# A change to a kernel

A Trainium2 kernel in raw Bass. Each change is traced through the code before it is run; then its result is given, and at the end why.

## The inputs

The reference program's inputs, by name, type and shape:

~~~text
L0_attn_hidden_states: float32 [2, 512, 512]
L0_attn_in_proj_w: float32 [18560, 512]
L0_attn_conv_w: float32 [10240, 1, 4]
L0_attn_conv_b: float32 [10240]
L0_attn_dt_bias: float32 [128]
L0_attn_A_log: float32 [128]
L0_attn_D: float32 [128]
L0_attn_norm_w: float32 [8192]
L0_attn_out_proj_w: float32 [512, 8192]
L0_ffn_base_W: float32 [512, 512]
L0_ffn_gate_W: float32 [28, 512]
L0_ffn_lora_A: float32 [28, 8, 512]
L0_ffn_lora_B: float32 [28, 512, 8]
~~~

## The kernel

This version passes the check below. Parts that the changes do not touch are left out, as marked.

~~~python
from contextlib import ExitStack
import concourse.bass as bass
from concourse import mybir
ALU = mybir.AluOpType
ACT = mybir.ActivationFunctionType
F32 = mybir.dt.float32
F32R = mybir.dt.float32r
BF16 = mybir.dt.bfloat16
U32 = mybir.dt.uint32
P = 128
BATCH = 2
SEQ = 512
HID = 512
HEADS = 128
HEAD_DIM = 64
GROUPS = 8
STATE = 128
D_INNER = HEADS * HEAD_DIM
GROUP_CH = D_INNER // GROUPS
EXPERTS = 28
RANK = 8
SCALING = 16 / RANK
EPS = 1e-5
KT = HID // P
CHUNKS = SEQ // P
STEPS = 2 * CHUNKS
HALF_HEADS = HEADS // GROUPS // 2
HALF_CH = HALF_HEADS * HEAD_DIM
HT = HALF_CH // P
LORA = EXPERTS * RANK
ROUTED = 256
LT = 2
LP = LORA // LT
CUM_ROWS = 3
PAR = 50 + 5 * HT
TILE_STEPS = [[("x1", 2)], [("x1", 3)], [("b", 0)], [("c", 0), ("x0", 0)],
              [("x0", 1)], [("x0", 2), ("x0", 3)], [("x1", 0)], [("x1", 1)]]
LAST_TILE_STEPS = [[("x1", 2)], [("x1", 3)], [], [], [], [], [], []]
FIRST_TILES = [("b", 0), ("c", 0), ("x0", 0), ("x0", 1), ("x0", 2), ("x0", 3), ("x1", 0), ("x1", 1)]
PAR_OF = {("x1", t): 5 * t for t in range(4)} | {("b", 0): 20, ("c", 0): 25} | {
    ("x0", t): 30 + 5 * t for t in range(4)}
PAR_D, PAR_NORM = 50, 50 + 3 * HT
TILES_G = sum(map(len, TILE_STEPS))
TILES_PRO = 1 + len(FIRST_TILES)
TILES_B = TILES_PRO + TILES_G * (GROUPS - 1) + sum(map(len, LAST_TILE_STEPS))
def ring_order(last):
    steps = LAST_TILE_STEPS if last else TILE_STEPS
    order = []
    for s in range(STEPS):
        if not (last and s == STEPS - 1):
            order.append(("gate", s))
        if s >= CHUNKS and not last:
            order.append(("bg", s))
        order += [("tile", s, i) for i in range(len(steps[s]))]
        order.append(("out", s))
    return {k: n for n, k in enumerate(order)}
RING = 3
RING_G = ring_order(False)
RING_LAST = ring_order(True)
HALF_0_TILES = FIRST_TILES.index(("x1", 0))
RING_PRO = {k: n for n, k in enumerate(
    [("dt",)] + [("tile", i) for i in range(HALF_0_TILES)] + [("bg", c) for c in range(CHUNKS)]
    + [("gate",)] + [("tile", i) for i in range(HALF_0_TILES, len(FIRST_TILES))])}
RING_EPI = {("base", c): c for c in range(RING)}
RING_B = len(RING_PRO) + len(RING_G) * (GROUPS - 1) + len(RING_LAST) + len(RING_EPI)
assert len(RING_G) % RING == 0 and TILES_G % 2 == 0
LOADS_B = 1 + 4 * GROUPS - 1 + 2
CREDIT = 2
def layer_kernel(nc, x_in, w_xbc, w_dt, w_gate, w_out, w_base, w_routed, w_lora_b, params,
                 dt_bias, a_log, ident_in, tri_in, rows_rhs_in, rows_lhs_in, expert_ids, out):
    cum_dram = nc.dram_tensor("cum_rows", [HEADS, CUM_ROWS, SEQ], BF16, kind="Internal").ap()
    with ExitStack() as ctx:
        def sb(name, shape, dt=F32):
            return ctx.enter_context(nc.sbuf_tensor(name, shape, dt))
        def ps(name, shape):
            return ctx.enter_context(nc.psum_tensor(name, shape, F32))
        def sem(name):
            return ctx.enter_context(nc.semaphore(name))
# ... lines 79 to 81 left out
        xn_hi = sb("xn_hi", [P, KT, SEQ], F32R)
        xn_lo = sb("xn_lo", [P, KT, SEQ], F32R)
        acc = sb("acc", [P, CHUNKS, HID])
        part = sb("part", [P, CHUNKS, HID])
        x_cm = sb("x_cm", [P, 2, HT, SEQ])
# ... lines 87 to 93 left out
        tile_raw = sb("tile_raw", [P, 2, KT * P])
        tile_hi = sb("tile_hi", [P, 2, KT * P], F32R)
        tile_lo = sb("tile_lo", [P, 2, KT * P], F32R)
        load_raw = sb("load_raw", [P, 4, HID])
# ... lines 98 to 115 left out
        xd = sb("xd", [P, HALF_CH])
# ... lines 117 to 136 left out
        bias = sb("bias", [HEADS, 1])
# ... lines 138 to 155 left out
        ring = ps("ring", [P, RING, 512])
        ps_diff = ps("ps_diff", [P, HALF_HEADS, P])
        ps_x = ps("ps_x", [P, 512])
        ps_y = ps("ps_y", [P, 512])
        ps_s = ps("ps_s", [P, 512])
# ... lines 161 to 165 left out
        x_loaded, cum_stored = sem("x_loaded"), sem("cum_stored")
        par_in, par_done = sem("par_in"), sem("par_done")
        tile_in = [sem("tile_in0"), sem("tile_in1")]
        tile_hi_done, tile_lo_done = sem("tile_hi_done"), sem("tile_lo_done")
        load_in = sem("load_in")
        gate_hi_done, gate_lo_done = sem("gate_hi_done"), sem("gate_lo_done")
# ... lines 172 to 174 left out
        ring_full, ring_free = sem("ring_full"), sem("ring_free")
# ... lines 176 to 189 left out
        var_done, rstd_done = sem("var_done"), sem("rstd_done")
        acc_done = sem("acc_done")
        ln_var, ln_pow, ln_out = sem("ln_var"), sem("ln_pow"), sem("ln_out")
        turned, turned_hi, turned_lo = sem("turned"), sem("turned_hi"), sem("turned_lo")
        dve_link, a_exp = sem("dve_link"), sem("a_exp")
        dt_abs, dt_exp, dt_w, dt_ln, dt_a = (sem(n) for n in ("dt_abs", "dt_exp", "dt_w", "dt_ln", "dt_a"))
        dt_turned = sem("dt_turned")
        cum_ready, cum_exps, cum_sub, cum_split = sem("cum_ready"), sem("cum_exps"), sem("cum_sub"), sem("cum_split")
        acc_zeroed = sem("acc_zeroed")
        routed_ready, base_last = sem("routed_ready"), sem("base_last")
        top_done, prob_exp, hg_done, hg_turned, hgt_done = (
            sem(n) for n in ("top_done", "prob_exp", "hg_done", "hg_turned", "hgt_done"))
        res_in, fin_done, out_stored = sem("res_in"), sem("fin_done"), sem("out_stored")
        def done(b, g, s, back=0):
            return g * STEPS + (CREDIT + b * GROUPS * STEPS + s - back + 1)
        def carried(b, g, s):
            n = 2 * (CHUNKS - 1)
            return g * n + (b * GROUPS * n + (s // CHUNKS) * (CHUNKS - 1) + s % CHUNKS + 1)
        def received(b, g, s):
            return carried(b, g, s - 1)
        def decayed(b, g, s):
            n = 2 * (CHUNKS - 2)
            return g * n + (b * GROUPS * n + (s // CHUNKS) * (CHUNKS - 2) + s % CHUNKS)
        def tile_no(b, g, s, i, last):
            steps = LAST_TILE_STEPS if last else TILE_STEPS
            return g * TILES_G + (b * TILES_B + TILES_PRO + sum(map(len, steps[:s])) + i)
        def tile_slot(b, s, i, last):
            n = tile_no(b, GROUPS - 1 if last else 0, s, i, last)
            return n % 2
        def ring_no(b, g, key, last):
            local = (RING_LAST if last else RING_G)[key]
            return g * len(RING_G) + (b * RING_B + len(RING_PRO) + local)
        def ring_slot(b, key, last):
            return ring_no(b, GROUPS - 1 if last else 0, key, last) % RING
        def first_no(b, i):
            return b * TILES_B + 1 + i
        def ring_pro(b, key):
            return b * RING_B + RING_PRO[key]
        def ring_epi(b, key):
            return (b + 1) * RING_B - len(RING_EPI) + RING_EPI[key]
        def half_no(b, g, h):
            return g * 2 + (b * 2 * GROUPS + h + 1)
        def gate_no(b, g, h):
            return g * 2 + (b * (2 * GROUPS + 2) + h + 1)
        def load_no(b, g, k):
            return g * (16 * 4) + 16 * (b * LOADS_B + 1 + k + 1)
        def par_no(b, g):
            return g + (b * (GROUPS + 1) + 2)
        def bg_no(b, g, c):
            return g * CHUNKS + (b * GROUPS * CHUNKS + c + 1)
        def gate_step(b, g, s):
            return g * STEPS + (b * GROUPS * STEPS + s + 1)
        def chunk(c):
            return slice(c * P, (c + 1) * P)
        def heads(g, s):
            return bass.ds(g * (2 * HALF_HEADS) + (s // CHUNKS) * HALF_HEADS, HALF_HEADS)
        def by_head(ap):
            return ap.rearrange("p (h d) -> p h d", h=HALF_HEADS)
        def over_dim(ap):
            return ap.unsqueeze(2).to_broadcast([P, HALF_HEADS, HEAD_DIM])
        def f(ap):
            return ap.bitcast(F32)
        def cm_of(tile):
            kind, t = tile
            return {"b": b_cm[:, :], "c": c_cm[:, :], "x0": x_cm[:, 0, t, :], "x1": x_cm[:, 1, t, :]}[kind]
        def next_tiles(s, last):
            if s == STEPS - 1:
                return [] if last else TILE_STEPS[0]
            return (LAST_TILE_STEPS if last else TILE_STEPS)[s + 1]
        def is_last(last, s):
            return last and s == STEPS - 1
        def run_groups(eng, body):
            with eng.Fori(0, GROUPS - 1) as g:
                body(g, False)
            body(GROUPS - 1, True)
        block = ctx.enter_context(nc.Block())
        @block.sync
        def _(sp):
# ... lines 268 to 274 left out
            def group_of(tile, g):
                return g if tile in (("x1", 2), ("x1", 3)) else g + 1
            def load_rows(b, g, s):
                sp.wait_ge(diff_done, done(b, g, s, 2))
                hb = g * 2 + s // CHUNKS
                rows = cum_dram[bass.ds(hb * HALF_HEADS, HALF_HEADS)]
                tokens = chunk(s % CHUNKS)
                sp.dma_start(rows_rhs[0:CUM_ROWS, s % 2, :].rearrange("a (q i) -> a q i", i=P),
                             rows.rearrange("q a t -> a q t")[:, :, tokens]).then_inc(rows_in[s % 2], 16)
                sp.dma_start(rows_lhs[CUM_ROWS:CUM_ROWS * (1 + HALF_HEADS), s % 2, :],
                             rows.rearrange("q a t -> (q a) t")[:, tokens]).then_inc(rows_in[s % 2], 16)
            def load_tile(b, tile, n, slot, group):
                kind, t = tile
                row = {"x0": t, "x1": HT + t, "b": 2 * HT, "c": 2 * HT + 1}[kind]
                src = w_xbc[group * (2 * HT + 2) + row] if isinstance(group, int) else \
                    w_xbc[bass.ds(group * (2 * HT + 2) + row, 1)].rearrange("a p n -> (a p) n")
                sp.wait_ge(tile_lo_done, n - 1)
                sp.dma_start(tile_raw[:, slot, :], src).then_inc(tile_in[slot], 16)
            def load(src, split, value):
                sp.wait_ge(split, value)
                sp.dma_start(load_raw[:, :, :].rearrange("p a n -> p (a n)"), src).then_inc(load_in, 16)
            def pick_half(w, g, h):
                if isinstance(g, int):
                    return w[2 * g + h]
                return w[bass.ds(g * 2 + h, 1)].rearrange("a p n -> (a p) n")
            for b in range(BATCH):
                sp.dma_start(par_next[:, :], params[0]).then_inc(par_in, 16)
                n = b * TILES_B
                if b:
                    sp.wait_ge(tile_lo_done, n - 1)
                sp.dma_start(tile_raw[:, n % 2, :], w_dt).then_inc(tile_in[n % 2], 16)
                for i, tile in enumerate(FIRST_TILES):
                    n = first_no(b, i)
                    if n >= 2:
                        load_tile(b, tile, n, n % 2, group_of(tile, -1))
                    else:
                        sp.dma_start(tile_raw[:, n % 2, :], w_xbc[2 * HT]).then_inc(tile_in[n % 2], 16)
                    if i == 0:
                        if b:
                            load(w_gate[0], gate_lo_done, b * (2 * GROUPS + 2))
                        else:
                            sp.dma_start(load_raw[:, :, :].rearrange("p a n -> p (a n)"), w_gate[0]).then_inc(load_in, 16)
                    if i == 2:
                        load(w_out[0], gate_lo_done, gate_no(b, 0, 0))
                        sp.wait_ge(par_done, par_no(b, -1))
                        sp.dma_start(par_next[:, :], params[1]).then_inc(par_in, 16)
                sp.wait_ge(cum_split, b + 1)
                sp.dma_start(cum_dram, cum_parts[:, :, :]).then_inc(cum_stored, 16)
# ... lines 323 to 326 left out
                def body(g, last):
                    for s in range(STEPS):
# ... lines 329 to 333 left out
                        if s == 1:
                            sp.wait_ge(wout_lo_first, half_no(b, g, 0))
                            load(pick_half(w_gate, g, 1), wout_lo_done, half_no(b, g, 0))
                            if not last:
                                sp.wait_ge(par_done, par_no(b, g))
                                sp.dma_start(par_next[:, :], params[bass.ds(g + 2, 1)].rearrange("a p n -> (a p) n")
                                             ).then_inc(par_in, 16)
# ... lines 341 to 351 left out
                run_groups(sp, body)
                sp.wait_ge(gate_lo_done, gate_no(b, GROUPS, 0))
                sp.dma_start(load_raw[:, 0:2, :].rearrange("p a n -> p (a n)"), w_routed).then_inc(load_in, 16)
                sp.wait_ge(y_turned, done(b, GROUPS - 1, STEPS - 1))
                sp.dma_start(x_cm[:, 0, :, :], x_in[b].rearrange("(c p) n -> p c n", p=P)).then_inc(res_in, 16)
                if b < BATCH - 1:
                    sp.wait_ge(acc_done, (b + 1) * GROUPS * CHUNKS)
                    sp.dma_start(part[:, :, :], x_in[b + 1].rearrange("(c p) n -> p c n", p=P)).then_inc(x_loaded, 16)
                for c in range(CHUNKS):
                    sp.wait_ge(fin_done, b * CHUNKS + c + 1)
                    sp.dma_start(out[b, chunk(c), :], x_cm[:, 0, c, :]).then_inc(out_stored, 16)
            sp.wait_ge(out_stored, 16 * BATCH * CHUNKS)
        @block.tensor
        def _(pe):
            def product(dst, pairs_lhs, pairs_rhs, group=False):
                n = len(pairs_lhs)
                for k, ((lh, ll), (rh, rl)) in enumerate(zip(pairs_lhs, pairs_rhs)):
                    nc.tensor.matmul(dst, lh, rh, start=(k == 0), stop=False)
                    nc.tensor.matmul(dst, lh, rl, start=False, stop=False)
                    last = nc.tensor.matmul(dst, ll, rh, start=False, stop=(k == n - 1 and not group))
                return last
            def ring_wait(r):
                if not isinstance(r, int) or r >= RING:
                    pe.wait_ge(ring_free, r - (RING - 1))
            def project_tile(n, slot, r, bank):
                pe.wait_ge(tile_lo_done, n + 1)
                ring_wait(r)
                last = product(ring[:, bank, :],
                               [(tile_hi[:, slot, chunk(k)], tile_lo[:, slot, chunk(k)]) for k in range(KT)],
                               [(xn_hi[:, k, :], xn_lo[:, k, :]) for k in range(KT)])
                last.then_inc(ring_full, 1)
            def gate_product(c, r, bank):
                ring_wait(r)
                product(ring[:, bank, :],
                        [(xn_hi[:, k, chunk(c)], xn_lo[:, k, chunk(c)]) for k in range(KT)],
                        [(wg_hi[:, k, :], wg_lo[:, k, :]) for k in range(KT)]).then_inc(ring_full, 1)
            def out_product(r, bank):
                ring_wait(r)
                product(ring[:, bank, :],
                        [(yt_hi[:, t, :], yt_lo[:, t, :]) for t in range(HT)],
                        [(wo_hi[:, t, :], wo_lo[:, t, :]) for t in range(HT)]).then_inc(ring_full, 1)
            def bg_product(c, r, bank):
                ring_wait(r)
                nc.tensor.transpose(ring[:, bank, 0:P], b_cm[:, chunk(c)], ident[:, :])
                nc.tensor.matmul(ring[:, bank, P:2 * P], b_cm[:, chunk(c)], c_cm[:, chunk(c)],
                                 start=True, stop=True).then_inc(ring_full, 1)
# ... lines 398 to 401 left out
            pe.sem_inc(ydiag_ready, CREDIT)
            pe.sem_inc(y_turned, CREDIT)
            def turn_normed(i, c):
                pe.wait_ge(ln_out, i + 1)
                if i >= 2:
                    pe.wait_ge(turned_lo, i - 1)
                bank = (ps_x, ps_s)[i % 2]
                for k in range(KT):
                    last = nc.tensor.transpose(bank[:, chunk(k)], x_cm[:, 1, c, chunk(k)], ident[:, :])
                last.then_inc(turned, 1)
            for b in range(BATCH):
                for c in range(CHUNKS):
                    turn_normed(2 * CHUNKS * b + c, c)
                pe.wait_ge(turned_lo, 2 * CHUNKS * b + CHUNKS)
                def first_tile(i):
                    n, r = first_no(b, i), ring_pro(b, ("tile", i))
                    project_tile(n, n % 2, r, r % RING)
                n, r = b * TILES_B, ring_pro(b, ("dt",))
                project_tile(n, n % 2, r, r % RING)
                first_tile(0)
                pe.wait_ge(ring_free, r + 1)
                for c in range(CHUNKS):
                    last = nc.tensor.transpose(ps_y[:, chunk(c)], xd[:, chunk(c)], ident[:, :])
                last.then_inc(dt_turned, 1)
                first_tile(1)
                first_tile(2)
                pe.wait_ge(dt_a, b + 1)
                a_all = y_off[:, :]
                nc.tensor.matmul(ps_x[:, :], tri[:, :], a_all, start=True, stop=True)
                nc.tensor.matmul(ps_s[:, :], ones[:, :], a_all, start=True, stop=True)
                for c in range(CHUNKS):
                    last = nc.tensor.matmul(ps_y[:, chunk(c)], a_all[:, chunk(c)], tri[:, :], start=True, stop=True)
                last.then_inc(cum_ready, 1)
                for i in range(3, HALF_0_TILES):
                    first_tile(i)
                for c in range(CHUNKS):
                    if c == 0:
                        pe.wait_ge(conv_done, first_no(b, 1) - b)
                    r = ring_pro(b, ("bg", c))
                    bg_product(c, r, r % RING)
                pe.wait_ge(gate_lo_done, gate_no(b, 0, 0))
                r = ring_pro(b, ("gate",))
                gate_product(0, r, r % RING)
# ... lines 445 to 457 left out
                def carry(g, s):
                    if s % CHUNKS > 0:
                        pe.wait_ge(st_lo_done, carried(b, g, s - 1))
                        product(ps_s[:, :], [(c_hi[:, s % CHUNKS, :], c_lo[:, s % CHUNKS, :])],
                                [(st_hi[:, :], st_lo[:, :])]).then_inc(yoff_ready, 1)
                def open_sum(g, s):
                    pe.wait_ge(dx_done, done(b, g, s))
                    pe.wait_ge(yt_lo_done, done(b, g, s, 1))
                    for t in range(HT):
                        nc.tensor.matmul(ps_y[:, chunk(t)], dx[:, t, :], ident[:, :], is_transpose=True,
                                         start=(t == 0), stop=False, skip_group_check=True)
# ... lines 469 to 532 left out
                def route(c):
                    pe.wait_ge(turned_lo, 2 * CHUNKS * b + CHUNKS + c + 1)
                    if c == 0:
                        pe.wait_ge(gate_lo_done, gate_no(b, GROUPS, 1))
                    product(routed[:, c, :], [(xn_hi[:, k, chunk(c)], xn_lo[:, k, chunk(c)]) for k in range(KT)],
                            [(wo_hi[:, k, 0:ROUTED], wo_lo[:, k, 0:ROUTED]) for k in range(KT)]
                            ).then_inc(routed_ready, 1)
# ... lines 540 to 565 left out
        def _(act):
            def hi_tile(slot, landed):
                act.wait_ge(tile_in[slot], landed)
                nc.scalar.activation(tile_hi[:, slot, :], tile_raw[:, slot, :], ACT.Copy).then_inc(tile_hi_done, 1)
            def hi_load(dst, value, tiles=range(KT), width=HID):
                act.wait_ge(load_in, value)
                for k in tiles:
                    src = load_raw[:, k, :] if width == HID else \
                        load_raw[:, 0:2, :].rearrange("p a n -> p (a n)")[:, k * width:(k + 1) * width]
                    nc.scalar.activation(dst[:, k, 0:width], src, ACT.Copy).then_inc(gate_hi_done, 1)
            def scale_wout(value, norm, tiles=range(HT)):
                act.wait_ge(load_in, value)
                for t in tiles:
                    nc.scalar.activation(load_raw[:, t, :], load_raw[:, t, :], ACT.Copy,
                                         scale=norm[:, t:t + 1]).then_inc(wout_scaled, 1)
            def hi_wout(n, q):
                act.wait_ge(wout_scaled, n * HT)
                nc.scalar.activation(wo_hi[:, 2 * q:2 * q + 2, :], load_raw[:, 2 * q:2 * q + 2, :],
                                     ACT.Copy).then_inc(wout_hi_done, 1)
            def scale_conv(tile, r, bank, buf):
                o = PAR_OF[tile]
                act.wait_ge(ring_full, r + 1)
                nc.scalar.activation(conv[:, buf, :], ring[:, bank, :], ACT.Identity,
                                     bias=par[:, o + 4:o + 5], scale=par[:, o + 3:o + 4]).then_inc(conv_scaled, 1)
            def tanh_conv(r, buf):
                act.wait_ge(ring_free, r + 1)
                nc.scalar.activation(conv_tanh[:, buf, :], conv[:, buf, :], ACT.Tanh).then_inc(conv_tanh_done, 1)
            def tanh_gate(r, bank):
                act.wait_ge(ring_full, r + 1)
                nc.scalar.activation(gate_tanh[:, :], ring[:, bank, :], ACT.Tanh, scale=0.5).then_inc(gate_tanh_done, 1)
            def hi_bg(c, r, bank):
                act.wait_ge(ring_full, r + 1)
                nc.scalar.activation(bt_hi[:, c, :], ring[:, bank, 0:P], ACT.Copy)
                nc.scalar.activation(c_hi[:, c, :], c_cm[:, chunk(c)], ACT.Copy).then_inc(bg_hi_done, 1)
            def hi_turned(i, c):
                act.wait_ge(turned, i + 1)
                nc.scalar.activation(xn_hi[:, :, chunk(c)], (ps_x, ps_s)[i % 2][:, :].rearrange("p (k t) -> p k t", k=KT),
                                     ACT.Copy).then_inc(turned_hi, 1)
            for q in (decay_done, xs_hi_done, mix_hi_done, sq_done, yt_hi_done):
                act.sem_inc(q, CREDIT)
            act.wait_ge(consts_in, 16 * 8)
            nc.scalar.activation(a_b[:, :], alog_b[:, :], ACT.Exp).then_inc(a_exp, 1)
            for b in range(BATCH):
                def first_tile(i):
                    n = first_no(b, i)
                    if i > 0:
                        act.wait_ge(ring_full, ring_pro(b, ("tile", i - 2) if i > 1 else ("dt",)) + 1)
                    elif b:
                        act.wait_ge(conv_done, n - 2 - b + (i == 0))
                    hi_tile(n % 2, 16 * (n // 2 + 1))
                def first_scale(i):
                    n = first_no(b, i)
                    r = ring_pro(b, ("tile", i))
                    if n - 2 - b > 0:
                        act.wait_ge(conv_done, n - 2 - b)
                    scale_conv(FIRST_TILES[i], r, r % RING, n % 2)
                def first_tanh(i):
                    tanh_conv(ring_pro(b, ("tile", i)), first_no(b, i) % 2)
                first_tile(-1)
                first_tile(0)
                hi_load(wg_hi, 16 * (b * LOADS_B + 1))
                for c in range(CHUNKS):
                    hi_turned(2 * CHUNKS * b + c, c)
                r = ring_pro(b, ("dt",))
                act.wait_ge(ring_full, r + 1)
                nc.scalar.activation(xd[:, :], ring[:, r % RING, :], ACT.Identity, bias=bias[:, 0:1]).then_inc(ring_free, 1)
                first_tile(1)
                act.wait_ge(dt_turned, b + 1)
                nc.scalar.activation(y_sum[:, :], ps_y[:, :], ACT.Abs).then_inc(dt_abs, 1)
                act.wait_ge(dt_abs, b + 1)
                nc.scalar.activation(y_sq[:, :], y_sum[:, :], ACT.Exp, scale=-1.0).then_inc(dt_exp, 1)
                act.wait_ge(par_done, par_no(b, -1))
                first_tile(2)
                first_scale(0)
# ... lines 640 to 664 left out
                def split_decay(g, s):
                    act.wait_ge(diff_done, done(b, g, s))
                    act.wait_ge(mix_done, done(b, g, s, 1))
                    nc.scalar.activation(decay[:, :, :], ps_diff[:, :, :], ACT.Abs).then_inc(diff_abs, 1)
                    act.wait_ge(diff_abs, gate_step(b, g, s))
                    nc.scalar.activation(decay[:, :, :], decay[:, :, :], ACT.Exp, scale=-1.0).then_inc(decay_done, 1)
                def hi_xs(g, s):
                    act.wait_ge(xs_done, done(b, g, s))
                    act.wait_ge(ydiag_ready, done(b, g, s, 1))
                    nc.scalar.activation(xs_hi[:, :], xs[:, :], ACT.Copy).then_inc(xs_hi_done, 1)
                def hi_mix(g, s):
                    act.wait_ge(mix_done, done(b, g, s))
                    nc.scalar.activation(mix_hi[:, :, :], mix[:, :, :], ACT.Copy).then_inc(mix_hi_done, 1)
                def hi_xd(g, s):
                    if s % CHUNKS < CHUNKS - 1:
                        act.wait_ge(xd_done, carried(b, g, s))
                        nc.scalar.activation(xd_hi[:, :], xd[:, :], ACT.Copy).then_inc(xd_hi_done, 1)
                def hi_next(g, s, last):
                    for i in range(len(next_tiles(s, last))):
                        slot = tile_slot(b, s + 1, i, last)
                        n0 = tile_no(b, 0, s + 1, i, last)
                        hi_tile(slot, g * (16 * TILES_G // 2) + 16 * (n0 // 2 + 1))
# ... lines 687 to 762 left out
        def _(pool):
            powers = [0]
            def power():
                powers[0] += 1
                pool.wait_ge(ln_var, powers[0])
                nc.gpsimd.tensor_tensor(ln_rstd[:, :], veps[:, :], minus_half[:, :].to_broadcast([P, CHUNKS]),
                                        ALU.pow).then_inc(ln_pow, 1)
            def lo_tile(n, slot):
                pool.wait_ge(tile_hi_done, n + 1)
                nc.gpsimd.tensor_tensor(tile_lo[:, slot, :], tile_raw[:, slot, :], f(tile_hi[:, slot, :]),
                                        ALU.subtract).then_inc(tile_lo_done, 1)
            def lo_load(dst, hi, value, width=HID):
                for k in range(KT):
                    pool.wait_ge(gate_hi_done, value * KT - (KT - 1 - k))
                    src = load_raw[:, k, :] if width == HID else \
                        load_raw[:, 0:2, :].rearrange("p a n -> p (a n)")[:, k * width:(k + 1) * width]
                    last = nc.gpsimd.tensor_tensor(dst[:, k, 0:width], src, f(hi[:, k, 0:width]), ALU.subtract)
                last.then_inc(gate_lo_done, 1)
            def make_dx(which, h, c):
                o = PAR_D + which * HT
                nc.gpsimd.tensor_tensor(dx[:, :, :], x_cm[:, h, :, chunk(c)],
                                        par[:, o:o + HT].unsqueeze(2).to_broadcast([P, HT, P]),
                                        ALU.mult).then_inc(dx_done, 1)
            pool.sem_inc(dx_done, CREDIT)
            pool.sem_inc(xs_lo_done, CREDIT)
            pool.sem_inc(y_done, CREDIT)
            nc.gpsimd.memset(minus_half[:, :], -0.5)
            nc.gpsimd.memset(ones[:, :], 1.0).then_inc(consts_done, 1)
            pool.wait_ge(consts_done, 1)
            for b in range(BATCH):
                for i in range(-1, 1):
                    lo_tile(first_no(b, i), first_no(b, i) % 2)
                power()
                nc.gpsimd.memset(acc[:, :, :], 0.0).then_inc(acc_zeroed, 1)
                lo_load(wg_lo, wg_hi, gate_no(b, 0, 0))
                for i in range(1, len(FIRST_TILES)):
                    lo_tile(first_no(b, i), first_no(b, i) % 2)
                def make_xd(g, s):
                    if s % CHUNKS < CHUNKS - 1:
                        pool.wait_ge(xs_done, done(b, g, s))
                        nc.gpsimd.tensor_tensor(by_head(xd[:, :]), by_head(xs[:, :]),
                                                over_dim(end_dec[:, s % CHUNKS, heads(g, s)]),
                                                ALU.mult).then_inc(xd_done, 1)
                def lo_xs(g, s):
                    pool.wait_ge(xs_hi_done, done(b, g, s))
                    nc.gpsimd.tensor_tensor(xs_lo[:, :], xs[:, :], xs_hi[:, :], ALU.subtract).then_inc(xs_lo_done, 1)
                def lo_xd(g, s):
                    if s % CHUNKS < CHUNKS - 1:
                        pool.wait_ge(xd_hi_done, carried(b, g, s))
                        nc.gpsimd.tensor_tensor(xd_lo[:, :], xd[:, :], f(xd_hi[:, :]),
                                                ALU.subtract).then_inc(xd_lo_done, 1)
                pool.wait_ge(conv_done, first_no(b, HALF_0_TILES - 1) - b)
                make_dx(0, 0, 0)
                pool.wait_ge(cum_exps, 2 * b + 2)
# ... lines 817 to 862 left out
                                                    over_dim(chunk_dec[:, c2, heads(g, s + 1)]),
                                                    ALU.mult).then_inc(state_decayed, 1)
                        for i in range(len(next_tiles(s, last)[:1])):
                            lo_tile(tile_no(b, g, s + 1, i, last), tile_slot(b, s + 1, i, last))
                run_groups(pool, body)
                lo_load(wo_lo, wo_hi, gate_no(b, GROUPS, 1), width=ROUTED)
                for _ in range(3):
                    power()
        @block.vector
        def _(dve):
            links = [0]
            def link(*instructions):
                for ins in instructions:
                    ins.then_inc(dve_link, 1)
                links[0] += len(instructions)
                dve.wait_ge(dve_link, links[0])
            norms = [0]
            def layer_norm(src, ready=None):
                made = []
                for c in range(CHUNKS):
                    if ready:
                        ready(c)
                    made.append(nc.vector.bn_stats(stats[:, c, :], src(c)))
                link(*made)
                link(*[nc.vector.bn_aggr(mv[:, c, :], stats[:, c, :]) for c in range(CHUNKS)])
                nc.vector.tensor_scalar(veps[:, :], mv[:, :, 1], EPS, None, ALU.add).then_inc(ln_var, 1)
                norms[0] += 1
                dve.wait_ge(ln_pow, norms[0])
            def normed(dst, src, c):
                return nc.vector.tensor_scalar(dst, src, mv[:, c, 0:1], ln_rstd[:, c:c + 1], ALU.subtract, ALU.mult)
            def lo_turned(i, c):
                dve.wait_ge(turned_hi, i + 1)
                nc.vector.tensor_tensor(xn_lo[:, :, chunk(c)], (ps_x, ps_s)[i % 2][:, :].rearrange("p (k t) -> p k t", k=KT),
                                        f(xn_hi[:, :, chunk(c)]), ALU.subtract).then_inc(turned_lo, 1)
            def tap_conv(tile, n, b, bank, buf):
                o = PAR_OF[tile]
                dve.wait_ge(conv_scaled, n - b)
                total = conv[:, buf, :]
                for d in (1, 2, 3):
                    if d > 1:
                        dve.wait_ge(conv_tapped, (n - b) * 2 - 2 + d - 1)
                    ins = nc.vector.scalar_tensor_tensor(
                        out=total[:, d:SEQ], in0=ring[:, bank, 0:SEQ - d], scalar=par[:, o + 3 - d:o + 4 - d],
                        in1=total[:, d:SEQ], op0=ALU.mult, op1=ALU.add)
                    ins.then_inc(ring_free if d == 3 else conv_tapped, 1)
            def make_conv(tile, n, b, buf):
                dve.wait_ge(conv_tanh_done, n - b)
                nc.vector.scalar_tensor_tensor(out=cm_of(tile), in0=conv_tanh[:, buf, :], scalar=1.0,
                                               in1=conv[:, buf, :], op0=ALU.add, op1=ALU.mult).then_inc(conv_done, 1)
            def make_gate(slot, bank, value):
                dve.wait_ge(gate_tanh_done, value)
                nc.vector.scalar_tensor_tensor(out=gate[:, slot, :], in0=gate_tanh[:, :], scalar=1.0,
                                               in1=ring[:, bank, :], op0=ALU.add, op1=ALU.mult).then_inc(ring_free, 1)
            def make_bg(c, bank, value):
                dve.wait_ge(bg_hi_done, value)
                nc.vector.tensor_tensor(bt_lo[:, c, :], ring[:, bank, 0:P], f(bt_hi[:, c, :]), ALU.subtract)
                nc.vector.tensor_tensor(gram[:, c, :], ring[:, bank, P:2 * P], tri[:, :], ALU.mult).then_inc(ring_free, 1)
                nc.vector.tensor_tensor(c_lo[:, c, :], c_cm[:, chunk(c)], f(c_hi[:, c, :]),
                                        ALU.subtract).then_inc(bg_lo_done, 1)
            def take_params(b, g):
                dve.wait_ge(par_in, g * 16 + 16 * (b * (GROUPS + 1) + 2))
                if not isinstance(g, int) or g >= 0:
                    dve.wait_ge(dx_done, done(b, g, 0))
                nc.vector.tensor_scalar(par[:, 0:PAR_D], par_next[:, 0:PAR_D], 0.5, None, ALU.mult)
                nc.vector.tensor_copy(par[:, PAR_D:PAR], par_next[:, PAR_D:PAR]).then_inc(par_done, 1)
                dve.wait_ge(par_done, par_no(b, g))
            def take_out(c, half, r, bank):
                dve.wait_ge(ring_full, r + 1)
                if half == 0:
                    nc.vector.tensor_copy(part[:, c, :], ring[:, bank, :]).then_inc(ring_free, 1)
                    return
                nc.vector.tensor_tensor(out_tmp[:, :], ring[:, bank, :], part[:, c, :], ALU.add).then_inc(ring_free, 1)
            def sum_out(c, r, normed):
                dve.wait_ge(rstd_done, normed)
                dve.wait_ge(ring_free, r + 1)
                nc.vector.scalar_tensor_tensor(out=acc[:, c, :], in0=out_tmp[:, :], scalar=rstd[:, c:c + 1],
                                               in1=acc[:, c, :], op0=ALU.mult, op1=ALU.add).then_inc(acc_done, 1)
            for q in (mix_done, mix_lo_done, xs_done, yt_lo_done):
                dve.sem_inc(q, CREDIT)
            dve.wait_ge(consts_in, 16 * 8)
            for slot in range(2):
                nc.vector.tensor_copy(rows_rhs[:, slot, :], decay[:, :, :].rearrange("p h i -> p (h i)"))
                nc.vector.tensor_copy(rows_lhs[:, slot, :], mix[:, 0, :])
            for b in range(BATCH):
                take_params(b, -1)
                dve.wait_ge(x_loaded, 16 * (b + 1))
                layer_norm(lambda c: part[:, c, :])
                for c in range(CHUNKS):
                    normed(x_cm[:, 1, c, :], part[:, c, :], c).then_inc(ln_out, 1)
                for c in range(CHUNKS):
                    lo_turned(2 * CHUNKS * b + c, c)
                def first_tap(i):
                    n, r = first_no(b, i), ring_pro(b, ("tile", i))
                    tap_conv(FIRST_TILES[i], n, b, r % RING, n % 2)
                def first_conv(i):
                    make_conv(FIRST_TILES[i], first_no(b, i), b, first_no(b, i) % 2)
                dve.wait_ge(dt_exp, b + 1)
                nc.vector.tensor_scalar(out_tmp[:, :], y_sq[:, :], 1.0, None, ALU.add).then_inc(dt_w, 1)
                first_tap(0)
                dve.wait_ge(dt_ln, b + 1)
                link(nc.vector.tensor_scalar(xs[:, :], out_tmp[:, :], -1.0, 1e-30, ALU.add, ALU.max))
                link(nc.vector.reciprocal(y_off[:, :], xs[:, :]))
                link(nc.vector.tensor_tensor(state[:, :], y_sum[:, :], y_off[:, :], ALU.mult))
# ... lines 966 to 973 left out
                                               in0=dt_all[:, :, :], scalar=-1.0,
                                               in1=a_b[:, None, :].to_broadcast([P, CHUNKS, HEADS]),
                                               op0=ALU.mult, op1=ALU.mult).then_inc(dt_a, 1)
                first_conv(0)
                first_tap(1)
                first_conv(1)
                dve.wait_ge(cum_exps, 2 * b + 1)
                link(nc.vector.tensor_copy(y_sum[:, :], ps_s[:, :]))
                nc.vector.tensor_tensor(out_tmp[:, :], y_sum[:, :], ps_x[:, :], ALU.subtract).then_inc(cum_sub, 1)
                link(nc.vector.tensor_copy(cum_parts[:, 0, :], ps_y[:, :]))
                link(nc.vector.tensor_tensor(state[:, :], ps_y[:, :], cum_parts[:, 0, :], ALU.subtract))
                link(nc.vector.tensor_copy(cum_parts[:, 1, :], state[:, :]))
                link(nc.vector.tensor_tensor(xs[:, :], state[:, :], cum_parts[:, 1, :], ALU.subtract))
                nc.vector.tensor_copy(cum_parts[:, 2, :], xs[:, :]).then_inc(cum_split, 1)
                if b:
                    dve.wait_ge(out_stored, 16 * CHUNKS * b)
                first_tap(2)
                for i in range(3, HALF_0_TILES):
                    first_tap(i)
                    first_conv(i - 1)
                first_conv(HALF_0_TILES - 1)
                for c in range(CHUNKS):
                    r = ring_pro(b, ("bg", c))
# ... lines 997 to 999 left out
                def make_xs(g, s):
                    dve.wait_ge(x_turned, done(b, g, s))
                    nc.vector.tensor_tensor(by_head(xs[:, :]), by_head(ps_x[:, :]),
                                            over_dim(dt_all[:, s % CHUNKS, heads(g, s)]), ALU.mult).then_inc(xs_done, 1)
                def make_mix(g, s):
                    c = s % CHUNKS
                    dve.wait_ge(decay_done, done(b, g, s))
                    nc.vector.tensor_tensor(mix[:, :, :], decay[:, :, :],
                                            gram[:, c:c + 1, :].to_broadcast([P, HALF_HEADS, P]),
                                            ALU.mult).then_inc(mix_done, 1)
                def lo_mix(g, s):
                    dve.wait_ge(mix_hi_done, done(b, g, s))
                    nc.vector.tensor_tensor(mix_lo[:, :, :], mix[:, :, :], mix_hi[:, :, :],
                                            ALU.subtract).then_inc(mix_lo_done, 1)
# ... lines 1014 to 1036 left out
                def close_step(g, s, last):
                    for i, tile in enumerate((LAST_TILE_STEPS if last else TILE_STEPS)[s]):
                        if tile == ("x1", 0):
                            dve.wait_ge(dx_done, done(b, g, STEPS - 1))
                        make_conv(tile, tile_no(b, g, s, i, last), b, tile_slot(b, s, i, last))
                    take_out(s % CHUNKS, s // CHUNKS, ring_no(b, g, ("out", s), last), ring_slot(b, ("out", s), last))
# ... lines 1043 to 1111 left out
                link(nc.vector.tensor_tensor(pick[:, 0, :, :], pick[:, 0, :, :], pick[:, 1, :, :], ALU.add))
                for c in range(CHUNKS):
                    nc.vector.tensor_tensor(hg[:, c, :].rearrange("p (e r) -> p e r", r=RANK),
                                            routed[:, c, EXPERTS:EXPERTS + LORA].rearrange("p (e r) -> p e r", r=RANK),
                                            pick[:, 0, c, :].unsqueeze(2).to_broadcast([P, EXPERTS, RANK]),
                                            ALU.mult).then_inc(hg_done, 1)
                r = [ring_epi(b, ("base", c)) for c in range(RING)]
                banks = [ring[:, n % RING, :] for n in r] + [ps_s[:, :]]
                def base_ready(c):
                    if c < RING:
                        dve.wait_ge(ring_full, r[c] + 1)
                    else:
                        dve.wait_ge(base_last, b + 1)
                layer_norm(lambda c: banks[c], base_ready)
                for c in range(CHUNKS):
                    if c >= 2:
                        dve.wait_ge(fin_done, b * CHUNKS + c - 1)
                    ins = normed(fin[:, c % 2, :], banks[c], c)
                    if c < RING:
                        ins.then_inc(ring_free, 1)
                        dve.wait_ge(ring_free, r[c] + 1)
                    else:
                        link(ins)
                    nc.vector.tensor_tensor(x_cm[:, 0, c, :], x_cm[:, 0, c, :], fin[:, c % 2, :],
                                            ALU.add).then_inc(fin_done, 1)
def kernel(L0_attn_hidden_states, L0_attn_in_proj_w, L0_attn_conv_w, L0_attn_conv_b, L0_attn_dt_bias,
# ... lines 1138 to 1142 left out
    def hidden_major(w):
        return np.asarray(w).T.reshape(KT, P, -1).transpose(1, 0, 2)
    w_in = np.asarray(L0_attn_in_proj_w)
    bc = GROUPS * STATE
    w_gate = w_in[:D_INNER].reshape(2 * GROUPS, HALF_CH, HID)
# ... lines 1148 to 1150 left out
    w_xbc = np.concatenate([w_x, w_b, w_c], 1).reshape(-1, P, HID)
    w_xbc = np.stack([hidden_major(t).reshape(P, -1) for t in w_xbc])
# ... lines 1153 to 1179 left out
    ins = {
# ... lines 1181 to 1196 left out
        "expert_ids": np.tile(np.arange(EXPERTS, dtype=np.float32), (P, 1)),
# ... lines 1198 to 1200 left out
    for name, a in ins.items():
        arrays[name] = np.ascontiguousarray(a)
        args[name] = nc.dram_tensor(name, a.shape, F32, kind="ExternalInput").ap()
    args["out"] = nc.dram_tensor("out", (BATCH, SEQ, HID), F32, kind="ExternalOutput").ap()
# ... lines 1205 to 1208 left out
~~~

## The check

Each version is built for the chip and then run in the instruction-level simulator with its race detector on. The run must end, and the outputs must be finite and agree with the reference within bounds. A version can fail by a data race, a semaphore race, a deadlock, NaN or inf, wrong values, a read of memory that it has not written, or a refusal by the build. The simulator fills memory that was never written with NaN and refuses most reads of bytes that still belong to an earlier tile. The race detector takes semaphore waits and drains, with what follows from them, as order. Queue order serves between TensorE's matmuls and transposes, except in the row-tile case below; on another engine it does not order a compute instruction's write after an earlier compute instruction's read, whatever the distance. It also counts as data races, when nothing orders them, two engines on one PSUM bank and 32-partition quadrant, reads included; two matmuls from different row tiles of one tiling mode into one bank and quadrant; and two Pool instructions in which different Q7 cores both read or both write the same 16 partitions, the cores being counted from each operand's start partition. A wait on an engine's compute instruction covers its earlier compute instructions. Most reads of SBUF or PSUM bytes last written under another tensor's name are refused, padding included.

## Change 1, to the kernel above

~~~diff
--- before.py
+++ after.py
@@ -193,7 +193,7 @@
         turned, turned_hi, turned_lo = sem("turned"), sem("turned_hi"), sem("turned_lo")
         dve_link, a_exp = sem("dve_link"), sem("a_exp")
         dt_abs, dt_exp, dt_w, dt_ln, dt_a = (sem(n) for n in ("dt_abs", "dt_exp", "dt_w", "dt_ln", "dt_a"))
-        dt_turned = sem("dt_turned")
+        dt_biased, dt_turned = sem("dt_biased"), sem("dt_turned")
         cum_ready, cum_exps, cum_sub, cum_split = sem("cum_ready"), sem("cum_exps"), sem("cum_sub"), sem("cum_split")
         acc_zeroed = sem("acc_zeroed")
         routed_ready, base_last = sem("routed_ready"), sem("base_last")
@@ -297,23 +297,27 @@
                 if isinstance(g, int):
                     return w[2 * g + h]
                 return w[bass.ds(g * 2 + h, 1)].rearrange("a p n -> (a p) n")
-            for b in range(BATCH):
+            def load_first(b):
+                if b:
+                    sp.wait_ge(par_done, par_no(b - 1, GROUPS - 1))
                 sp.dma_start(par_next[:, :], params[0]).then_inc(par_in, 16)
                 n = b * TILES_B
                 if b:
                     sp.wait_ge(tile_lo_done, n - 1)
                 sp.dma_start(tile_raw[:, n % 2, :], w_dt).then_inc(tile_in[n % 2], 16)
-                for i, tile in enumerate(FIRST_TILES):
+                n = first_no(b, 0)
+                if b:
+                    load_tile(b, FIRST_TILES[0], n, n % 2, 0)
+                    load(w_gate[0], gate_lo_done, b * (2 * GROUPS + 2))
+                else:
+                    sp.dma_start(tile_raw[:, n % 2, :], w_xbc[2 * HT]).then_inc(tile_in[n % 2], 16)
+                    sp.dma_start(load_raw[:, :, :].rearrange("p a n -> p (a n)"), w_gate[0]).then_inc(load_in, 16)
+                load_tile(b, FIRST_TILES[1], n + 1, (n + 1) % 2, 0)
+            load_first(0)
+            for b in range(BATCH):
+                for i in range(2, len(FIRST_TILES)):
                     n = first_no(b, i)
-                    if n >= 2:
-                        load_tile(b, tile, n, n % 2, group_of(tile, -1))
-                    else:
-                        sp.dma_start(tile_raw[:, n % 2, :], w_xbc[2 * HT]).then_inc(tile_in[n % 2], 16)
-                    if i == 0:
-                        if b:
-                            load(w_gate[0], gate_lo_done, b * (2 * GROUPS + 2))
-                        else:
-                            sp.dma_start(load_raw[:, :, :].rearrange("p a n -> p (a n)"), w_gate[0]).then_inc(load_in, 16)
+                    load_tile(b, FIRST_TILES[i], n, n % 2, group_of(FIRST_TILES[i], -1))
                     if i == 2:
                         load(w_out[0], gate_lo_done, gate_no(b, 0, 0))
                         sp.wait_ge(par_done, par_no(b, -1))
@@ -357,6 +361,7 @@
                 if b < BATCH - 1:
                     sp.wait_ge(acc_done, (b + 1) * GROUPS * CHUNKS)
                     sp.dma_start(part[:, :, :], x_in[b + 1].rearrange("(c p) n -> p c n", p=P)).then_inc(x_loaded, 16)
+                    load_first(b + 1)
                 for c in range(CHUNKS):
                     sp.wait_ge(fin_done, b * CHUNKS + c + 1)
                     sp.dma_start(out[b, chunk(c), :], x_cm[:, 0, c, :]).then_inc(out_stored, 16)
@@ -405,7 +410,7 @@
                 pe.wait_ge(ln_out, i + 1)
                 if i >= 2:
                     pe.wait_ge(turned_lo, i - 1)
-                bank = (ps_x, ps_s)[i % 2]
+                bank = (ps_x, ps_y)[i % 2]
                 for k in range(KT):
                     last = nc.tensor.transpose(bank[:, chunk(k)], x_cm[:, 1, c, chunk(k)], ident[:, :])
                 last.then_inc(turned, 1)
@@ -419,12 +424,12 @@
                 n, r = b * TILES_B, ring_pro(b, ("dt",))
                 project_tile(n, n % 2, r, r % RING)
                 first_tile(0)
-                pe.wait_ge(ring_free, r + 1)
+                pe.wait_ge(dt_biased, b + 1)
                 for c in range(CHUNKS):
                     last = nc.tensor.transpose(ps_y[:, chunk(c)], xd[:, chunk(c)], ident[:, :])
                 last.then_inc(dt_turned, 1)
-                first_tile(1)
-                first_tile(2)
+                for i in range(1, 4):
+                    first_tile(i)
                 pe.wait_ge(dt_a, b + 1)
                 a_all = y_off[:, :]
                 nc.tensor.matmul(ps_x[:, :], tri[:, :], a_all, start=True, stop=True)
@@ -432,7 +437,7 @@
                 for c in range(CHUNKS):
                     last = nc.tensor.matmul(ps_y[:, chunk(c)], a_all[:, chunk(c)], tri[:, :], start=True, stop=True)
                 last.then_inc(cum_ready, 1)
-                for i in range(3, HALF_0_TILES):
+                for i in range(4, HALF_0_TILES):
                     first_tile(i)
                 for c in range(CHUNKS):
                     if c == 0:
@@ -599,7 +604,7 @@
                 nc.scalar.activation(c_hi[:, c, :], c_cm[:, chunk(c)], ACT.Copy).then_inc(bg_hi_done, 1)
             def hi_turned(i, c):
                 act.wait_ge(turned, i + 1)
-                nc.scalar.activation(xn_hi[:, :, chunk(c)], (ps_x, ps_s)[i % 2][:, :].rearrange("p (k t) -> p k t", k=KT),
+                nc.scalar.activation(xn_hi[:, :, chunk(c)], (ps_x, ps_y)[i % 2][:, :].rearrange("p (k t) -> p k t", k=KT),
                                      ACT.Copy).then_inc(turned_hi, 1)
             for q in (decay_done, xs_hi_done, mix_hi_done, sq_done, yt_hi_done):
                 act.sem_inc(q, CREDIT)
@@ -628,7 +633,8 @@
                     hi_turned(2 * CHUNKS * b + c, c)
                 r = ring_pro(b, ("dt",))
                 act.wait_ge(ring_full, r + 1)
-                nc.scalar.activation(xd[:, :], ring[:, r % RING, :], ACT.Identity, bias=bias[:, 0:1]).then_inc(ring_free, 1)
+                nc.scalar.activation(xd[:, :], ring[:, r % RING, :], ACT.Identity,
+                                     bias=bias[:, 0:1]).then_inc(dt_biased, 1)
                 first_tile(1)
                 act.wait_ge(dt_turned, b + 1)
                 nc.scalar.activation(y_sum[:, :], ps_y[:, :], ACT.Abs).then_inc(dt_abs, 1)
@@ -789,10 +795,12 @@
             nc.gpsimd.memset(minus_half[:, :], -0.5)
             nc.gpsimd.memset(ones[:, :], 1.0).then_inc(consts_done, 1)
             pool.wait_ge(consts_done, 1)
-            for b in range(BATCH):
+            def open_sequence(b):
+                power()
                 for i in range(-1, 1):
                     lo_tile(first_no(b, i), first_no(b, i) % 2)
-                power()
+            open_sequence(0)
+            for b in range(BATCH):
                 nc.gpsimd.memset(acc[:, :, :], 0.0).then_inc(acc_zeroed, 1)
                 lo_load(wg_lo, wg_hi, gate_no(b, 0, 0))
                 for i in range(1, len(FIRST_TILES)):
@@ -866,8 +874,11 @@
                             lo_tile(tile_no(b, g, s + 1, i, last), tile_slot(b, s + 1, i, last))
                 run_groups(pool, body)
                 lo_load(wo_lo, wo_hi, gate_no(b, GROUPS, 1), width=ROUTED)
-                for _ in range(3):
-                    power()
+                power()
+                power()
+                if b < BATCH - 1:
+                    open_sequence(b + 1)
+                power()
         @block.vector
         def _(dve):
             links = [0]
@@ -892,7 +903,7 @@
                 return nc.vector.tensor_scalar(dst, src, mv[:, c, 0:1], ln_rstd[:, c:c + 1], ALU.subtract, ALU.mult)
             def lo_turned(i, c):
                 dve.wait_ge(turned_hi, i + 1)
-                nc.vector.tensor_tensor(xn_lo[:, :, chunk(c)], (ps_x, ps_s)[i % 2][:, :].rearrange("p (k t) -> p k t", k=KT),
+                nc.vector.tensor_tensor(xn_lo[:, :, chunk(c)], (ps_x, ps_y)[i % 2][:, :].rearrange("p (k t) -> p k t", k=KT),
                                         f(xn_hi[:, :, chunk(c)]), ALU.subtract).then_inc(turned_lo, 1)
             def tap_conv(tile, n, b, bank, buf):
                 o = PAR_OF[tile]
@@ -939,23 +950,29 @@
                                                in1=acc[:, c, :], op0=ALU.mult, op1=ALU.add).then_inc(acc_done, 1)
             for q in (mix_done, mix_lo_done, xs_done, yt_lo_done):
                 dve.sem_inc(q, CREDIT)
+            def open_sequence(b):
+                dve.wait_ge(x_loaded, 16 * (b + 1))
+                layer_norm(lambda c: part[:, c, :])
+                for c in range(CHUNKS):
+                    normed(x_cm[:, 1, c, :], part[:, c, :], c).then_inc(ln_out, 1)
+                take_params(b, -1)
+            def close_input(b):
+                for c in range(CHUNKS):
+                    lo_turned(2 * CHUNKS * b + c, c)
             dve.wait_ge(consts_in, 16 * 8)
             for slot in range(2):
                 nc.vector.tensor_copy(rows_rhs[:, slot, :], decay[:, :, :].rearrange("p h i -> p (h i)"))
                 nc.vector.tensor_copy(rows_lhs[:, slot, :], mix[:, 0, :])
+            open_sequence(0)
+            close_input(0)
             for b in range(BATCH):
-                take_params(b, -1)
-                dve.wait_ge(x_loaded, 16 * (b + 1))
-                layer_norm(lambda c: part[:, c, :])
-                for c in range(CHUNKS):
-                    normed(x_cm[:, 1, c, :], part[:, c, :], c).then_inc(ln_out, 1)
-                for c in range(CHUNKS):
-                    lo_turned(2 * CHUNKS * b + c, c)
                 def first_tap(i):
                     n, r = first_no(b, i), ring_pro(b, ("tile", i))
                     tap_conv(FIRST_TILES[i], n, b, r % RING, n % 2)
                 def first_conv(i):
                     make_conv(FIRST_TILES[i], first_no(b, i), b, first_no(b, i) % 2)
+                dve.wait_ge(dt_biased, b + 1)
+                dve.sem_inc(ring_free, 1)
                 dve.wait_ge(dt_exp, b + 1)
                 nc.vector.tensor_scalar(out_tmp[:, :], y_sq[:, :], 1.0, None, ALU.add).then_inc(dt_w, 1)
                 first_tap(0)
@@ -977,6 +994,7 @@
                 first_conv(0)
                 first_tap(1)
                 first_conv(1)
+                first_tap(2)
                 dve.wait_ge(cum_exps, 2 * b + 1)
                 link(nc.vector.tensor_copy(y_sum[:, :], ps_s[:, :]))
                 nc.vector.tensor_tensor(out_tmp[:, :], y_sum[:, :], ps_x[:, :], ALU.subtract).then_inc(cum_sub, 1)
@@ -987,7 +1005,6 @@
                 nc.vector.tensor_copy(cum_parts[:, 2, :], xs[:, :]).then_inc(cum_split, 1)
                 if b:
                     dve.wait_ge(out_stored, 16 * CHUNKS * b)
-                first_tap(2)
                 for i in range(3, HALF_0_TILES):
                     first_tap(i)
                     first_conv(i - 1)
@@ -1115,6 +1132,8 @@
                                             routed[:, c, EXPERTS:EXPERTS + LORA].rearrange("p (e r) -> p e r", r=RANK),
                                             pick[:, 0, c, :].unsqueeze(2).to_broadcast([P, EXPERTS, RANK]),
                                             ALU.mult).then_inc(hg_done, 1)
+                if b < BATCH - 1:
+                    open_sequence(b + 1)
                 r = [ring_epi(b, ("base", c)) for c in range(RING)]
                 banks = [ring[:, n % RING, :] for n in r] + [ps_s[:, :]]
                 def base_ready(c):
@@ -1123,6 +1142,8 @@
                     else:
                         dve.wait_ge(base_last, b + 1)
                 layer_norm(lambda c: banks[c], base_ready)
+                if b < BATCH - 1:
+                    close_input(b + 1)
                 for c in range(CHUNKS):
                     if c >= 2:
                         dve.wait_ge(fin_done, b * CHUNKS + c - 1)
~~~

### Trace

1. The hunks in order.
- Semaphore `dt_biased` is added.
- SP: `load_first(b)` gathers par, dt tile, tiles 0 and 1, and `w_gate[0]`. It is called before the loop and, for b+1, before the stores of b. It adds a wait on `par_done`.
- PE: `turn_normed` uses `ps_x`/`ps_y` instead of `ps_x`/`ps_s`. The dt transposes wait on `dt_biased`. `first_tile(3)` moves before the cum matmuls.
- ACT: `hi_turned` uses the new banks, and the dt bias increments `dt_biased`.
- Pool: `open_sequence` is power, then two `lo_tile`. For b+1 it sits between tail powers 2 and 3.
- DVE: `lo_turned` uses the new banks. `open_sequence` and `close_input` are hoisted around the base norm, `take_params` follows `normed`, `dve.sem_inc(ring_free, 1)` is added, and `first_tap(2)` moves before `cum_exps`.

2. SP counts for b=0. `TILES_G` is 10, `TILES_PRO` 9, `TILES_B` 9+70+2=81. The dt tile is n=0, then tile 1 in slot 1. Tile 2 in slot 0 waits `tile_lo_done` >= 1. This is the old order. Pool now runs `power()` before that first `lo_tile`, so SP depends on DVE's `consts_in` and `x_loaded`. The `x_loaded` DMA and the constants are issued in unprinted lines; the printed lines after `load_first(0)` issue neither for b=0.

3. SP counts for b=1. `par_no(0, 7)` = 9, the ninth parameter copy, so `par_next` is free. The tenth load brings `par_in` to 160, exactly what `take_params(1, -1)` waits for (16*(9+2)-16). The dt tile n=81, slot 1, waits for 80, which is tile 79's split. Tile 82 waits for 81. `w_gate[0]` waits `gate_lo_done` >= 18 = `gate_no(0, 8, 1)`, the routed split. Tile 83 waits for 82, tile 81's split.

4. Can SP's wait for 82 close a cycle, since the stores of b=0 follow it? Pool reaches tile 81 after power 3 of the tail. ACT's `first_tile(-1)` needs `conv_done` >= 78 and `tile_in[1]` >= 16*41; `first_tile(0)` needs 80 and 16*42. There are 80 convs in b=0, and slots 1 and 0 have 41 and 42 loads. None needs `fin_done` or `out_stored`. DVE's only `out_stored` wait is in b=1 after `cum_split`. No cycle on the printed lines.

5. Powers against norms. The old tail had three powers. DVE's sequence is now two tail norms, the input norm of b+1, then the base norm. Pool has power, power, `open_sequence` power, two `lo_tile`, power. The numbers match. The base norm waits for Pool's two splits, which wait for ACT's b=1 opening, not for the base norm.

6. Same-engine write after read on DVE: `normed` of b+1 reads `mv` and `ln_rstd`, and the base norm's `bn_aggr` rewrites `mv`. Between them `take_params` ends with `dve.wait_ge(par_done, par_no(b, g))`, a wait on a later DVE instruction, which covers the four `normed`. `stats` is covered by `link`. `ln_rstd` is rewritten by Pool only after `ln_var` of the base norm. `veps` is rewritten after `ln_pow`. This order is closed by the moved `take_params`.

7. `x_cm[:, 1]` for b+1 is written while the second turn of b once read it. DVE has passed `lo_turned` for i=4..7, needed for routing, so `turned` covers PE's reads. `part` is reloaded after `acc_done` >= 32, and both open `normed` and stats follow `x_loaded`.

8. Banks. For i=8..11 PE writes `ps_x` and `ps_y`, while DVE may still read base chunk 3 in `ps_s` and chunks 0 to 2 in `ring`. These are separate banks, which is what the changed tuple gives. PE's waits before reuse in the tail, after `hg` transposes, are unprinted; `hgt_done` before the final products would cover them. The dt transposes into `ps_y` follow `turned_lo` >= 12 and `dt_biased`. The cum matmul into `ps_s` follows `dt_a`, which follows DVE's linked read of chunk 3.

9. `close_input(1)` precedes the base `normed`. It needs `turned_hi`, thus ACT's `hi_load(wg_hi)` and PE's turns. `w_gate[0]` was issued before SP's wait on tile 81's split. PE's turns need only `ln_out` and `turned_lo`. After that PE's dt product waits for base bank 0's release, which DVE performs after `close_input`; no wait runs backwards.

10. Does `hi_load(wg_hi)` overwrite weights that base products still read? Earlier the load came after all `fin_done`; that shield is gone. DVE goes from `hg_done` to the norm without a turned copy, and Pool cannot reach PSUM, so ACT appears to make `hgt` after `hg_turned`. A wait on a PE instruction covers earlier PE matmuls. If the base products precede the hg transposes, this orders the write. Those lines are left out. `wg_lo` is written after power 4, whose DVE norm waited on `ring_full` and `base_last`.

11. `ring_free`. In b=1 the dt release could have met the three base releases, had ACT still incremented it. DVE now waits `dt_biased` >= b+1 and increments, after having waited for base release 3. The next increment is tap 0 on the same engine, so a count has one meaning. Tile 2 (r=3) waits for 1, behind ACT's read of bank 0.

12. PE's `first_tile(3)`: r=4 needs `ring_free` >= 2, given by `first_tap(0)`, which precedes `dt_a` on DVE. It also needs ACT's `first_tile(3)`, waiting `ring_full` for tile 1. ACT's place for it against `cum_ready` is left out. If it stood after the cum exponentials, this would hang.

13. DVE's `first_tap(2)` now precedes `cum_sub`. It needs `first_scale(2)`, which needs `conv_done` >= 1, met by `first_conv(0)`. If ACT waited `cum_sub` before that scale, this would hang too; that order is unprinted. Its conv buffer is 3%2=1, whose tile 0 was finished. It writes no `x_cm`, so leaving the `out_stored` wait below it is harmless; `first_conv(2)` still follows that wait.

14. Early ACT work of b=1 (`xd`, `y_sum`) can overlap DVE's last `fin` work. Whether `fin` shares bytes with those is left out. Printed names differ.

15. Weighing. The printed waits and counts agree, and the hazards created by overlap have matching countermeasures: banks, `dt_biased`, `par_done`, and power order. The riskiest new access is the `mv` rewrite after early `normed`, closed by the wait at the end of `take_params`. The remaining risk is in unprinted ACT order (a hang) or an alias (a data race). The forecast is a pass.

Verdict before the run: it passes the check (chance of passing: 69 in 100).

### Result

The version passed the check.

## Why change 1 passed

A near version failed with a semaphore race:

~~~text
SemaphoreRace: Activation (I-5388) increments semaphore 120:ring_free from 244 to 245 and is not ordered after DVE (I-8058)'s wait for it >= 243, which can be met by DVE (I-8056) (incremented it to 243) and also by this update: on hardware the wait may pass after either.
~~~

From that version to this one:

~~~diff
--- before.py
+++ after.py
@@ -194,5 +194,5 @@
         dve_link, a_exp = sem("dve_link"), sem("a_exp")
         dt_abs, dt_exp, dt_w, dt_ln, dt_a = (sem(n) for n in ("dt_abs", "dt_exp", "dt_w", "dt_ln", "dt_a"))
-        dt_turned = sem("dt_turned")
+        dt_biased, dt_turned = sem("dt_biased"), sem("dt_turned")
         cum_ready, cum_exps, cum_sub, cum_split = sem("cum_ready"), sem("cum_exps"), sem("cum_sub"), sem("cum_split")
         acc_zeroed = sem("acc_zeroed")
@@ -425,5 +425,5 @@
                 project_tile(n, n % 2, r, r % RING)
                 first_tile(0)
-                pe.wait_ge(ring_free, r + 1)
+                pe.wait_ge(dt_biased, b + 1)
                 for c in range(CHUNKS):
                     last = nc.tensor.transpose(ps_y[:, chunk(c)], xd[:, chunk(c)], ident[:, :])
@@ -634,5 +634,6 @@
                 r = ring_pro(b, ("dt",))
                 act.wait_ge(ring_full, r + 1)
-                nc.scalar.activation(xd[:, :], ring[:, r % RING, :], ACT.Identity, bias=bias[:, 0:1]).then_inc(ring_free, 1)
+                nc.scalar.activation(xd[:, :], ring[:, r % RING, :], ACT.Identity,
+                                     bias=bias[:, 0:1]).then_inc(dt_biased, 1)
                 first_tile(1)
                 act.wait_ge(dt_turned, b + 1)
@@ -971,4 +972,6 @@
                 def first_conv(i):
                     make_conv(FIRST_TILES[i], first_no(b, i), b, first_no(b, i) % 2)
+                dve.wait_ge(dt_biased, b + 1)
+                dve.sem_inc(ring_free, 1)
                 dve.wait_ge(dt_exp, b + 1)
                 nc.vector.tensor_scalar(out_tmp[:, :], y_sq[:, :], 1.0, None, ALU.add).then_inc(dt_w, 1)
~~~

The easiest place to break is `ring_free` where the sequences overlap. `RING_B` is 14 + 210 + 17 + 3 = 244, so the base products of b=0 have r = 241, 242, 243. DVE waits for 242, 243 and 244 before reading each `fin` slot. The dt product of b=1 has r = 244, and its `ring_wait` asks only for 242. DVE's first base release lets it start. In the near version ACT then incremented `ring_free` itself while DVE could still be waiting for 243. The message names exactly this: ACT's increment is not ordered after DVE's wait for 243, which DVE's own increment or ACT's could meet.

In this version ACT signals `dt_biased`. DVE runs `dve.wait_ge(dt_biased, b + 1)` and `dve.sem_inc(ring_free, 1)` only after its three base waits. PE's dt transposes wait for `dt_biased`, and the ring bank is still released only after ACT's read. The rule comes from the message: an increment that could meet another engine's wait must be ordered after that wait, or after the increments that the wait counts.

The kernel before the change also had ACT increment `ring_free`. There DVE made `ln_out` for b=1 after the whole base loop, and PE's turns, hence the dt product, waited for it. Early `open_sequence(b + 1)` and `close_input(b + 1)` removed that shield.

On a chip. No chip run of this version is shown, and a pass in the simulator leaves that open.

The trace in hindsight. The forecast was right. Step 11 decided it: it saw that an ACT release could have met the base releases, and that DVE's increment comes after its own waits. It did not work out 242, 243 and 244. Steps 2, 8, 10, 12, 13 and 14 rested partly on left-out lines, and step 10 guessed who makes `hgt`. The pass settles the hang doubts of steps 12 and 13 for this build, and the checker found no race behind steps 8, 10 and 14.

To carry over. When the next sequence's opening is moved ahead of the previous one's tail, list every engine that increments a shared counting semaphore and check that each increment is ordered after the tail's waits it could satisfy, or after the increments that those waits count. A producer's wait for a lower count does not give that order.
